# A change to a kernel

A Trainium2 kernel in raw Bass. Each change is traced through the code before it is run; then its result is given, and at the end why.

## The inputs

From the reference program:

~~~python
kernel_name = 'mk_gnn_resnorm_d4_gnn_r32_65c6c1'
~~~

The reference program's inputs, by name, type and shape:

~~~text
x: float32 [3125, 128]
src: int32 [53125]
dst: int32 [53125]
edge_attr_9: float32 [53125, 9]
edge_weight: float32 [53125]
L0_gnn_W_in: float32 [128, 128]
L0_gnn_b_in: float32 [128]
L0_gnn_Wq: float32 [128, 128]
L0_gnn_bq: float32 [128]
L0_gnn_Wk: float32 [128, 128]
L0_gnn_bk: float32 [128]
L0_gnn_Wv: float32 [128, 128]
L0_gnn_bv: float32 [128]
L2_gnn_W: float32 [128, 128]
L2_gnn_att_src: float32 [4, 32]
L2_gnn_att_dst: float32 [4, 32]
L2_gnn_bias: float32 [128]
L2_gnn_gamma: float32 [128]
L2_gnn_beta: float32 [128]
L3_gnn_w0: float32 [32, 1, 32]
L3_gnn_w1: float32 [32, 1, 32]
L3_gnn_w2: float32 [32, 1, 32]
L3_gnn_w3: float32 [32, 1, 32]
L3_gnn_w4: float32 [32, 1, 32]
~~~

## The kernel

This version passes the check below. Parts that the changes do not touch are left out, as marked.

~~~python
import numpy as np
import concourse.bass as bass
from concourse import mybir
from contextlib import ExitStack
F32 = mybir.dt.float32
I32 = mybir.dt.int32
ALU = mybir.AluOpType
ACT = mybir.ActivationFunctionType
AX = mybir.AxisListType.X
P = 128
N = 3125
E = 53125
D = 128
G = 4
GE = G * P
NG = 2 * -(-E // (2 * GE))
EP = NG * GE
TN = -(-N // P)
NC = TN * P
TW = TN + 1
NP = TW * P
PAD_DST = NC - 1
# ... lines 23 to 37 stand in the diff
        size = int(np.prod(shape[1:]))
        bank = self.stack.enter_context(self.nc.psum_tensor(f"{self.name}_{name}", [P, -(-size // 512) * 512], F32))
        dims = " ".join(f"d{k}" for k in range(1, len(shape)))
# ... lines 41 to 47 stand in the diff
    shape = list(ap.shape)
    return ap.unsqueeze(axis).to_broadcast(shape[:axis] + [n] + shape[axis:])
def prepare(nc, d, c):
    with Stage(nc, "prep") as s:
        zeros = s.sb("zeros", [P, NC])
        cur = s.sb("cur", [P, EP // P], I32)
        prv = s.sb("prv", [P, EP // P], I32)
        src = s.sb("src", [P, EP // P], I32)
        brk = s.sb("brk", [P, EP // P])
        key = s.sb("key", [P, EP // P])
        end = s.sb("end", [1, 1])
        iota_i = s.sb("iota_i", [P, P], I32)
        pid_i = s.sb("pid_i", [P, 1], I32)
        loaded, zeroed, made, iotas, ones, moved, brk_ready, key_ready, stored = (
            s.sem(n) for n in ("loaded", "zeroed", "made", "iotas", "ones", "moved", "brk_ready", "key_ready",
# ... lines 63 to 65 left out
        def _(sp):
            sp.dma_start(cur[:], d.dst[1:EP + 1].rearrange("(p c) -> p c", p=P)).then_inc(loaded, 16)
            sp.dma_start(prv[:], d.dst[0:EP].rearrange("(p c) -> p c", p=P)).then_inc(loaded, 16)
            sp.dma_start(src[:], d.src.rearrange("(p c) -> p c", p=P)).then_inc(loaded, 16)
            sp.dma_start(c.bases[:], d.bases).then_inc(loaded, 16)
# ... lines 71 to 75 left out
            sp.dma_start(d.A[TRASH:TRASH + P].rearrange("(p r) -> p r", p=P), zeros[:, 0:1]).then_inc(stored, 16)
            sp.dma_start(d.brk[EP:EP + 1].rearrange("(p r) -> p r", p=1), end[:]).then_inc(stored, 16)
            sp.wait_ge(brk_ready, 1)
            sp.dma_start(d.brk[0:EP].rearrange("(p c) -> p c", p=P), brk[:]).then_inc(stored, 16)
            sp.wait_ge(key_ready, 1)
            sp.dma_start(d.key.rearrange("(p c) -> p c", p=P), key[:]).then_inc(stored, 16)
            sp.wait_ge(loaded, 80)
            sp.wait_ge(stored, 16 * (TN + 4))
        @block.gpsimd
        def _(pool):
            nc.gpsimd.memset(c.ident[:], 1.0).then_inc(ones, 1)
            nc.gpsimd.memset(c.lower[:], 1.0).then_inc(ones, 1)
            nc.gpsimd.iota(iota_i[:], pattern=[[1, P]], base=0, channel_multiplier=0).then_inc(iotas, 1)
            nc.gpsimd.iota(pid_i[:], pattern=[[0, 1]], base=0, channel_multiplier=1).then_inc(iotas, 1)
            pool.wait_ge(ones, 2)
            nc.gpsimd.affine_select(out=c.ident[:], in_=c.ident[:], compare_op=ALU.is_equal, fill=0.0,
                                    base=0, pattern=[[-1, P]], channel_multiplier=1).then_inc(made, 1)
            nc.gpsimd.affine_select(out=c.lower[:], in_=c.lower[:], compare_op=ALU.is_gt, fill=0.0,
                                    base=0, pattern=[[-1, P]], channel_multiplier=1).then_inc(made, 1)
            pool.wait_ge(made, 2)
        @block.vector
        def _(dve):
            nc.vector.memset(zeros[:], 0.0).then_inc(zeroed, 1)
            nc.vector.memset(end[:], -MASK).then_inc(zeroed, 1)
            dve.wait_ge(iotas, 2)
            nc.vector.tensor_copy(c.iota[:], iota_i[:]).then_inc(moved, 1)
            nc.vector.tensor_copy(c.pid[:], pid_i[:]).then_inc(moved, 1)
            dve.wait_ge(loaded, 80)
            nc.vector.tensor_tensor(brk[:], prv[:], cur[:], ALU.subtract).then_inc(moved, 1)
            dve.wait_ge(moved, 3)
            nc.vector.tensor_scalar(c.trash[:], c.pid[:], float(TRASH), None, ALU.add).then_inc(moved, 1)
# ... lines 107 to 110 left out
def node_tables(nc, c, s, loads, fix, w_row, stores, hidden=None, b_row=None):
# ... lines 112 to 119 left out
    loaded, cleared, weights, chained, staged, transposed, xt_ready, hid, ht_ready, multiplied, rows_ready = (
        s.sem(n) for n in ("loaded", "cleared", "weights", "chained", "staged", "transposed", "xt_ready", "hid",
                           "ht_ready", "multiplied", "rows_ready"))
# ... lines 123 to 125 left out
    def _(sp):
# ... lines 127 to 138 left out
        count = [0]
# ... lines 140 to 162 left out
    def _(act):
# ... lines 164 to 172 left out
    def _(pe):
# ... lines 174 to 203 left out
def gat_tables(nc, d, c):
    H, HD = 4, 32
# ... lines 206 to 221 left out
TPW = D + 7 * U
def tensor_tables(nc, d, c):
    C0, C1 = (1 / 64) ** 0.5 / 10 ** 0.5, (3 / 96) ** 0.5 / 10 ** 0.5
    third = 3 ** -0.5
    scale = [C0, C1 * third, C1 * third, C0 * third, C1]
    with Stage(nc, "tpw") as s:
# ... lines 228 to 231 left out
        for i in range(3):
            comp = slice(U + i, P, 3)
            loads += [(v2[comp, i, :], d.w[2]), (sV[comp, 0, i, :], d.w[3]), (sV[comp, 1, i, :], d.w[4])]
        def clear(chain):
            chain(nc.vector.memset(w[:], 0.0))
            chain(nc.vector.memset(v2[:], 0.0))
        def finish(chain):
            chain(nc.vector.tensor_scalar(w[:, 0:U], w[:, 0:U], scale[0], None, ALU.mult))
            chain(nc.vector.tensor_scalar(w[:, U:D].rearrange("p (w i) -> p i w", i=3), v2[:], scale[2], None,
                                          ALU.mult))
            chain(nc.vector.tensor_scalar(sU, sU, scale[1], None, ALU.mult))
# ... lines 243 to 272 stand in the diff
        p_score = s.ps("p_score", [H, GE])
        p_top = s.ps("p_top", [P, G, H])
# ... lines 275 to 488 stand in the diff
        sq = s.sb("sq", [P, TN, D])
        stats = s.sb("stats", [P, 3, TN])
        rows = s.sb("rows", [P, 3, D])
        p_t = [s.ps(f"p_t{k}", [P, 4, P]) for k in range(7)]
        loaded, chained, quotient, flipped, asked, rooted, ended, stored = (
            s.sem(n) for n in ("loaded", "chained", "quotient", "flipped", "asked", "rooted", "ended", "stored"))
        block = s.block()
        quads = [(k, min(k + 4, TN)) for k in range(0, TN, 4)]
        x = c.x[:, 0:TN, :]
        yt, den = c.acc[:, 0, 0:NC], c.acc[:, 1, 0:NC]
        @block.sync
        def _(sp):
            if inner:
                for k in range(3):
                    sp.dma_start(rows[:, k, :], bc(inner[k], 0, P)).then_inc(loaded, 16)
# ... lines 504 to 511 left out
        def _(pe):
            pe.wait_ge(quotient, 1)
            for q, (a, z) in enumerate(quads):
                for t in range(a, z):
                    last = nc.tensor.transpose(p_t[q][:, t - a, :], c.acc[:, 0, t * P:(t + 1) * P], c.ident[:])
                last.then_inc(flipped, 1)
        @block.scalar
        def _(act):
# ... lines 520 to 524 left out
        def _(dve):
            count = [0]
            def chain(instruction):
                count[0] += 1
                instruction.then_inc(chained, 1)
                dve.wait_ge(chained, count[0])
            norms = [0]
            def layernorm():
# ... lines 533 to 538 left out
                nc.vector.tensor_scalar(var, var, 1.0 / D, EPS, ALU.mult, ALU.add).then_inc(asked, 1)
# ... lines 540 to 547 left out
            dve.sem_inc(quotient, 1)
            if inner:
                dve.wait_ge(loaded, 48)
            bias, gamma, beta = (bc(rows[:, k, :], 1, TN) for k in range(3))
            for q, (a, z) in enumerate(quads):
                dve.wait_ge(flipped, q + 1)
                other = bias[:, a:z, :] if inner else x[:, a:z, :]
                chain(nc.vector.tensor_tensor(y[:, a:z, :], p_t[q][:, 0:z - a, :], other, ALU.add))
            if inner:
                layernorm()
                chain(nc.vector.tensor_tensor(y[:], y[:], gamma, ALU.mult))
                chain(nc.vector.tensor_tensor(y[:], y[:], beta, ALU.add))
                chain(nc.vector.tensor_tensor(y[:], y[:], x, ALU.add))
            layernorm()
# ... lines 562 to 574 stand in the diff
        p_h = s.ps("p_h", [P, len(chunks) * CH])
        p_t = s.ps("p_t", [P, 4, P])
# ... lines 577 to 597 stand in the diff
        def _(pe):
            for q, (a, z) in enumerate(quads):
                if q:
                    pe.wait_ge(x01_ready, q)
                for t in range(a, z):
                    last = nc.tensor.transpose(p_t[:, t - a, :], c.x[:, t, :], c.ident[:])
                last.then_inc(x_flipped, 1)
            pe.wait_ge(h_ready, len(quads))
            pe.wait_ge(x01_ready, len(quads))
            pe.wait_ge(kept_in, 16 * KEEP)
# ... lines 608 to 614 stand in the diff
                        last = nc.tensor.matmul(p_h[:, a:z], h[:, k, :], rows[:, a:z], start=k == 0,
                                                stop=k == TN - 1)
                        if k == TN - 1:
                            last.then_inc(block_done, 1)
                    if KEEP <= k < TN - 1:
                        last.then_inc(used[slot], 1)
                    elif k == TN - 1:
                        pe.wait_ge(block_done, (i + 1) * len(chunks))
                        pe.sem_inc(used[slot], 1)
                for q, (a, z) in enumerate(quads):
                    pe.wait_ge(evacuated, i * len(chunks) + (z * P + CH - 1) // CH)
                    pe.wait_ge(h_ready, i * len(quads) + len(quads) + q)
                    for t in range(a, z):
                        last = nc.tensor.transpose(p_t[:, t - a, :], ht[:, t * P:(t + 1) * P], c.ident[:])
                    last.then_inc(flipped, 1)
                pe.wait_ge(h_ready, i * len(quads) + 2 * len(quads))
        @block.vector
        def _(dve):
            for q, (a, z) in enumerate(quads):
                dve.wait_ge(x_flipped, q + 1)
                nc.vector.tensor_scalar(x01[:, a * P:z * P], p_t[:, 0:z - a, :].rearrange("p t n -> p (t n)"),
                                        ALPHA, None, ALU.mult).then_inc(x01_ready, 1)
            with dve.Fori(0, STEPS) as i:
                for n, (a, z) in enumerate(chunks):
                    dve.wait_ge(block_done, i * len(chunks) + (n + 1))
                    nc.vector.scalar_tensor_tensor(ht[:, a:z], p_h[:, a:z], 1.0 - ALPHA, x01[:, a:z], ALU.mult,
                                                   ALU.add).then_inc(evacuated, 1)
        @block.scalar
        def _(act):
            for a, z in quads:
                nc.scalar.copy(h[:, a:z, :], c.x[:, a:z, :]).then_inc(h_ready, 1)
            with act.Fori(0, STEPS) as i:
                for q, (a, z) in enumerate(quads):
                    act.wait_ge(flipped, i * len(quads) + (q + 1))
                    nc.scalar.copy(h[:, a:z, :], p_t[:, 0:z - a, :]).then_inc(h_ready, 1)
def tensor_edges(nc, d, c):
    a, b6, c6 = 10 ** -0.5, 30 ** -0.5, 2 * 30 ** -0.5
    with Stage(nc, "tp") as s:
        two = range(2)
# ... lines 654 to 656 left out
        cols = [s.sb(f"cols{b}", [P, 4 * G], I32) for b in two]
        gat = [s.sb(f"gat{b}", [P, G, TPW]) for b in two]
        off = [s.sb(f"off{b}", [P, G]) for b in two]
        away = s.sb("away", [P, GE])
        pick = [s.sb(f"pick{b}", [P, G, P]) for b in two]
        msg = [s.sb(f"msg{b}", [P, G, 5, P]) for b in two]
        p_sum = [s.ps(f"p_sum{b}", [P, G, P]) for b in two]
        attr_in, passed, chained, offsets, awayed, picked, messages, summed, done = (
            s.sem(n) for n in ("attr_in", "passed", "chained", "offsets", "awayed", "picked", "messages", "summed",
                               "done"))
        ready = [s.sem(f"ready{b}") for b in two]
        gathered = [s.sem(f"gathered{b}") for b in two]
        block = s.block()
        @block.sync
        def _(sp):
# ... lines 672 to 678 left out
        def _(pool):
# ... lines 680 to 688 left out
        def _(act):
# ... lines 690 to 701 left out
        def _(dve):
# ... lines 703 to 718 left out
            with dve.Fori(0, NG // 2) as i:
# ... lines 720 to 741 left out
                for b in two:
                    g = i * 2 + b
                    dve.wait_ge(summed, g + 1)
                    for t in range(G):
                        base = dve.value_load(c.bases[0:1, bass.ds(g * G + t, 1)], min_val=0, max_val=NC - 1)
                        at = c.acc[:, 0, bass.ds(base, P)]
                        nc.vector.tensor_tensor(at, at, p_sum[b][:, t, :], ALU.add).then_inc(done, 1)
                        dve.wait_ge(done, g * G + (2 * G + t + 1))
        @block.tensor
        def _(pe):
            with pe.Fori(0, NG // 2) as i:
                for b in two:
                    g = i * 2 + b
                    pe.wait_ge(picked, g + 1)
                    pe.wait_ge(messages, (g + 1) * 6)
                    for t in range(G):
                        for k in range(5):
                            last = nc.tensor.matmul(p_sum[b][:, t, :], msg[b][:, t, k, :], pick[b][:, t, :],
                                                    start=k == 0, stop=k == 4)
                    last.then_inc(summed, 1)
# ... lines 762 to 764 left out
        self.src = args["src"]
        self.dst = args["dst"]
        self.bases = args["bases"]
        self.cols = args["cols"]
        self.wcol = args["wcol"]
# ... lines 770 to 781 left out
        self.bias = args["bias"]
# ... lines 783 to 787 left out
def build(nc, args, out, upto=12):
# ... lines 789 to 791 left out
    d.A = scratch("A", (NC * NC + P,))
    d.brk = scratch("brk", (EP + 1,))
    d.key = scratch("key", (EP,))
    d.q_rows = scratch("q_rows", (NP, D))
    d.kv_rows = scratch("kv_rows", (NP, 2 * D))
    d.xw_rows = scratch("xw_rows", (NP, D + 4))
    d.dst_rows = scratch("dst_rows", (NP, 4))
    d.tp_rows = scratch("tp_rows", (NP, TPW))
    with Stage(nc, "all") as s:
        c.x = s.sb("x", [P, TW, D])
        c.acc = s.sb("acc", [P, 2, NP])
        c.bases = s.sb("bases", [1, NG * G], I32)
        c.ident = s.sb("ident", [P, P])
        c.lower = s.sb("lower", [P, P])
        c.iota = s.sb("iota", [P, P])
        c.pid = s.sb("pid", [P, 1])
# ... lines 808 to 819 stand in the diff
                 lambda: tensor_edges(nc, d, c),
                 lambda: finish_layer(nc, d, c, "fin3", out=out)]
        for step in steps[:upto]:
            step()
def lay_out(inputs):
    a = {k: np.asarray(v) for k, v in inputs.items()}
    pad = EP - E
    src = np.concatenate([a["src"].astype(np.int32), np.arange(pad, dtype=np.int32)])
    dst = np.concatenate([a["dst"].astype(np.int32), np.full(pad, PAD_DST, np.int32)])
    w = np.concatenate([a["edge_weight"], np.zeros(pad, np.float32)])
# ... lines 830 to 833 left out
    bases = dst[::P]
    after = np.concatenate([dst[1:], np.full(1, NC, np.int32)])
    cols = np.concatenate([by_group(src), by_group(dst), by_group(np.repeat(bases, P)), by_group(after)], axis=2)
# ... lines 837 to 858 left out
~~~

## The check

Each version is built for the chip and then run in the instruction-level simulator with its race detector on. The run must end, and the outputs must be finite and agree with the reference within bounds. A version can fail by a data race, a semaphore race, a deadlock, NaN or inf, wrong values, a read of memory that it has not written, or a refusal by the build. The simulator fills memory that was never written with NaN and refuses most reads of bytes that still belong to an earlier tile. The race detector takes semaphore waits and drains, with what follows from them, as order. Queue order serves between TensorE's matmuls and transposes, except in the row-tile case below; on another engine it does not order a compute instruction's write after an earlier compute instruction's read, whatever the distance. It also counts as data races, when nothing orders them, two engines on one PSUM bank and 32-partition quadrant, reads included; two matmuls from different row tiles of one tiling mode into one bank and quadrant; and two Pool instructions in which different Q7 cores both read or both write the same 16 partitions, the cores being counted from each operand's start partition. A wait on an engine's compute instruction covers its earlier compute instructions. Most reads of SBUF or PSUM bytes last written under another tensor's name are refused, padding included.

## Change 1, to the kernel above

~~~diff
--- before.py
+++ after.py
@@ -23,15 +23,18 @@
 MASK = 1.0e30
 TRASH = NC * NC
 EPS = 1.0e-5
+RING = 4
 STEPS = 10
 ALPHA = 0.1
 class Stage:
     def __init__(self, nc, name):
-        self.nc, self.name, self.stack = nc, name, ExitStack()
+        self.nc, self.name, self.stack, self.sems = nc, name, ExitStack(), []
     def __enter__(self):
         return self
     def __exit__(self, *error):
-        return self.stack.__exit__(*error)
+        closed = self.stack.__exit__(*error)
+        self.nc.clear_and_free_semaphores(self.sems)
+        return closed
     def sb(self, name, shape, dtype=F32):
         return self.stack.enter_context(self.nc.sbuf_tensor(f"{self.name}_{name}", shape, dtype))
     def ps(self, name, shape):
@@ -41,7 +44,8 @@
         sizes = {f"d{k}": shape[k] for k in range(2, len(shape))}
         return bank[0:shape[0], 0:size].rearrange(f"p ({dims}) -> p {dims}", **sizes)
     def sem(self, name):
-        return self.stack.enter_context(self.nc.semaphore(f"{self.name}_{name}"))
+        self.sems.append(self.nc.alloc_semaphore(name=f"{self.name}_{name}"))
+        return self.sems[-1]
     def block(self):
         return self.stack.enter_context(self.nc.Block())
 def bc(ap, axis, n):
@@ -243,30 +247,45 @@
             for n in range(2):
                 chain(nc.vector.tensor_scalar(sV[:, n], sV[:, n], scale[3 + n], None, ALU.mult))
         node_tables(nc, c, s, loads, Fix(clear, finish), w, [(d.tp_rows, 0, TPW)])
-def softmax_edges(nc, d, c, name, H, window, table, V0, acc, scatter):
+def pipeline(engine, slot, ahead, behind=0):
+    first = -(-behind // RING)
+    last = (NG - ahead) // RING
+    for g in range(-ahead, first * RING):
+        slot(g // RING, g % RING)
+    with engine.Fori(first, last) as turn:
+        for place in range(RING):
+            slot(turn, place)
+    for g in range(last * RING, NG + behind):
+        slot(g // RING, g % RING)
+def later(turn, place, k):
+    return turn + (place + k) // RING, (place + k) % RING
+def inside(turn, place):
+    return not isinstance(turn, int) or 0 <= turn * RING + place < NG
+def softmax_edges(nc, d, c, name, H, window, table, V0, scatter):
     dots = H == 8
     WD, TD, HD = window.shape[1], table.shape[1], D // H
+    acc = c.acc
     with Stage(nc, name) as s:
-        two = range(2)
-        cols = [s.sb(f"cols{b}", [P, 4 * G], I32) for b in two]
-        dst_row = [s.sb(f"dst_row{b}", [P, GE], I32) for b in two]
-        brk_row = [s.sb(f"brk_row{b}", [H, GE + 1]) for b in two]
-        win = [s.sb(f"win{b}", [P, G, WD]) for b in two]
-        gat = [s.sb(f"gat{b}", [P, G, TD]) for b in two]
-        off = [s.sb(f"off{b}", [P, 2, G]) for b in two]
+        ring = range(RING)
+        cols = [s.sb(f"cols{b}", [P, 4 * G], I32) for b in ring]
+        dst_row = [s.sb(f"dst_row{b}", [P, GE], I32) for b in ring]
+        brk_row = [s.sb(f"brk_row{b}", [H, GE + 1]) for b in ring]
+        win = [s.sb(f"win{b}", [P, G, WD]) for b in ring]
+        gat = [s.sb(f"gat{b}", [P, G, TD]) for b in ring]
+        off = [s.sb(f"off{b}", [P, 2, G]) for b in ring]
         away = s.sb("away", [P, 2, GE])
-        pick = [s.sb(f"pick{b}", [P, G, P]) for b in two]
-        pick_t = [s.sb(f"pick_t{b}", [P, G, P]) for b in two]
+        pick = [s.sb(f"pick{b}", [P, G, P]) for b in ring]
+        pick_t = [s.sb(f"pick_t{b}", [P, G, P]) for b in ring]
         prod = s.sb("prod", [P, G, D])
-        score = [s.sb(f"score{b}", [P, G, H]) for b in two]
+        score = [s.sb(f"score{b}", [P, G, H]) for b in ring]
         run = s.sb("run", [H, GE])
-        top = [s.sb(f"top{b}", [H, GE]) for b in two]
+        top = [s.sb(f"top{b}", [H, GE]) for b in ring]
         step_up = s.sb("step_up", [H, 1])
         decay = s.sb("decay", [H, 1])
         decay_f = s.sb("decay_f", [P, 1])
         less = s.sb("less", [P, G, H])
         prob = s.sb("prob", [P, G, D])
-        count = [s.sb(f"count{b}", [P, 2, G]) for b in two]
+        count = [s.sb(f"count{b}", [P, 2, G]) for b in ring]
         msg = s.sb("msg", [P, G, D])
         spread = s.sb("spread", [H, P])
         p_exp = s.ps("p_exp", [P, G, WD])
@@ -275,214 +294,256 @@
         p_decay = s.ps("p_decay", [P, 1])
         p_sum = s.ps("p_sum", [P, G, 2, P])
         if scatter:
-            key_row = [s.sb(f"key_row{b}", [P, GE]) for b in two]
-            wcol = [s.sb(f"wcol{b}", [P, G]) for b in two]
+            key_row = [s.sb(f"key_row{b}", [P, GE]) for b in ring]
+            wcol = [s.sb(f"wcol{b}", [P, G]) for b in ring]
             key = s.sb("key", [P, G])
-            same = s.sb("same", [P, G, P])
+            earlier = s.sb("earlier", [P, GE])
+            same = [s.sb(f"same{t}", [P, (t + 1) * P]) for t in range(G)]
             repeats = s.sb("repeats", [P, G])
             first = s.sb("first", [P, G])
             to_f = s.sb("to_f", [P, G])
-            to = [s.sb(f"to{b}", [P, G], I32) for b in two]
-            add = [s.sb(f"add{b}", [P, G]) for b in two]
+            to = [s.sb(f"to{b}", [P, G], I32) for b in ring]
+            add = [s.sb(f"add{b}", [P, G]) for b in ring]
             p_add = s.ps("p_add", [P, G])
-            same_ready, added, targets, added_up = (
-                s.sem(n) for n in ("same_ready", "added", "targets", "added_up"))
-        ready = [s.sem(f"ready{b}") for b in two]
-        gathered = [s.sem(f"gathered{b}") for b in two]
-        (passed, offsets, messages, done, picked, expanded, scored, flipped, topped, lowered, exped, weighed, summed, vec, spread_ready,
-         awayed) = (s.sem(n) for n in ("passed", "offsets", "messages", "done", "picked", "expanded", "scored", "flipped", "topped", "lowered",
-                                       "exped", "weighed", "summed", "vec", "spread_ready", "awayed"))
+            same_ready, added, targets, sums, added_up = (
+                s.sem(n) for n in ("same_ready", "added", "targets", "sums", "added_up"))
+        ready = [s.sem(f"ready{b}") for b in ring]
+        gathered = [s.sem(f"gathered{b}") for b in ring]
+        (passed, began, offsets, awayed, picked, expanded, scored, flipped, topped, topped_t, decayed, decayed_f,
+         lowered, exped, messages, summed, offset_steps, score_steps, top_steps, rescaled, done) = (s.sem(n) for n in (
+             "passed", "began", "offsets", "awayed", "picked", "expanded", "scored", "flipped", "topped",
+             "topped_t", "decayed", "decayed_f", "lowered", "exped", "messages", "summed", "offset_steps",
+             "score_steps", "top_steps", "rescaled", "done"))
         LOADS = (3 + G + (2 if scatter else 0)) * 16
-        VEC = 3 + G + (1 if dots else 5) + (G + 4 if scatter else 0)
+        STARTS = 3 + (2 if scatter else 0)
         pattern = "p t (d h) -> p t d h" if dots else "p t (h d) -> p t h d"
         block = s.block()
         @block.sync
         def _(sp):
-            with sp.Fori(0, NG // 2) as i:
-                for b in two:
-                    g = i * 2 + b
-                    sp.wait_ge(done, g + 1)
-                    sp.dma_start(cols[b][:], d.cols[bass.ds(g, 1), :, :]).then_inc(ready[b], 16)
-                    sp.dma_start(dst_row[b][:], bc(d.dst[bass.ds(g * GE + 1, GE)], 0, P)).then_inc(ready[b], 16)
-                    sp.dma_start(brk_row[b][:], bc(d.brk[bass.ds(g * GE, GE + 1)], 0, H)).then_inc(ready[b], 16)
-                    if scatter:
-                        sp.dma_start(key_row[b][:], bc(d.key[bass.ds(g * GE, GE)], 0, P)).then_inc(ready[b], 16)
-                        sp.dma_start(wcol[b][:], d.wcol[bass.ds(g, 1), :, :]).then_inc(ready[b], 16)
-                    for t in range(G):
-                        base = sp.value_load(c.bases[0:1, bass.ds(g * G + t, 1)], min_val=0, max_val=NC - 1)
-                        sp.dma_start(win[b][:, t, :], window[bass.ds(base, P), :]).then_inc(ready[b], 16)
+            def load(turn, b):
+                if isinstance(turn, int) and turn == 0:
+                    pass
+                else:
+                    sp.wait_ge(done, turn * (RING * G) + (b - RING + 1) * G)
+                g = turn * RING + b
+                sp.dma_start(cols[b][:], d.cols[bass.ds(g, 1), :, :]).then_inc(ready[b], 16)
+                sp.dma_start(dst_row[b][:], bc(d.dst[bass.ds(g * GE + 1, GE)], 0, P)).then_inc(ready[b], 16)
+                sp.dma_start(brk_row[b][:], bc(d.brk[bass.ds(g * GE, GE + 1)], 0, H)).then_inc(ready[b], 16)
+                if scatter:
+                    sp.dma_start(key_row[b][:], bc(d.key[bass.ds(g * GE, GE)], 0, P)).then_inc(ready[b], 16)
+                    sp.dma_start(wcol[b][:], d.wcol[bass.ds(g, 1), :, :]).then_inc(ready[b], 16)
+                for t in range(G):
+                    base = sp.value_load(c.bases[0:1, bass.ds(g * G + t, 1)], min_val=0, max_val=NC - 1)
+                    sp.dma_start(win[b][:, t, :], window[bass.ds(base, P), :]).then_inc(ready[b], 16)
+            for b in ring:
+                load(0, b)
+            with sp.Fori(1, NG // RING) as turn:
+                for b in ring:
+                    load(turn, b)
         @block.gpsimd
         def _(pool):
-            with pool.Fori(0, NG // 2) as i:
-                for b in two:
-                    g = i * 2 + b
-                    pool.wait_ge(ready[b], (i + 1) * LOADS)
+            def gather(turn, b):
+                pool.wait_ge(ready[b], (turn + 1) * LOADS)
+                pool.sem_inc(passed, 1)
+                for t in range(G):
+                    pool.indirect_dma_start(
+                        gat[b][:, t, :], None, table,
+                        bass.IndirectOffsetOnAxis(ap=cols[b][:, t:t + 1], axis=0)).then_inc(gathered[b], 16)
+            def slot(turn, b):
+                if scatter and inside(turn, b):
+                    g = turn * RING + b
+                    pool.wait_ge(targets, g + 1)
+                    pool.wait_ge(sums, g + 1)
                     pool.sem_inc(passed, 1)
                     for t in range(G):
                         pool.indirect_dma_start(
-                            gat[b][:, t, :], None, table,
-                            bass.IndirectOffsetOnAxis(ap=cols[b][:, t:t + 1], axis=0)).then_inc(gathered[b], 16)
-                    if scatter:
-                        pool.wait_ge(targets, (g + 1) * 2)
-                        pool.sem_inc(passed, 1)
-                        for t in range(G):
-                            pool.indirect_dma_start(
-                                d.A.rearrange("(n o) -> n o", o=1),
-                                bass.IndirectOffsetOnAxis(ap=to[b][:, t:t + 1], axis=0),
-                                add[b][:, t:t + 1], None, compute_op=ALU.add).then_inc(added_up, 16)
-                            pool.wait_ge(added_up, (g * G + (t + 1)) * 16)
-                            pool.sem_inc(passed, 1)
+                            d.A.rearrange("(n o) -> n o", o=1),
+                            bass.IndirectOffsetOnAxis(ap=to[b][:, t:t + 1], axis=0),
+                            add[b][:, t:t + 1], None, compute_op=ALU.add).then_inc(added_up, 16)
+                if inside(*later(turn, b, 2)):
+                    gather(*later(turn, b, 2))
+                if scatter and inside(turn, b):
+                    pool.wait_ge(added_up, (turn * RING + (b + 1)) * (G * 16))
+                    pool.sem_inc(passed, 1)
+            pipeline(pool, slot, 2)
         @block.scalar
         def _(act):
-            with act.Fori(0, NG // 2) as i:
-                for b in two:
-                    g = i * 2 + b
-                    act.wait_ge(offsets, (g + 1) * 2)
-                    act.wait_ge(ready[b], (i + 1) * LOADS)
+            def one_hots(turn, b):
+                g = turn * RING + b
+                act.wait_ge(offsets, (g + 1) * 2)
+                act.wait_ge(ready[b], (turn + 1) * LOADS)
+                for t in range(G):
+                    nc.scalar.activation(away[:, 0, t * P:(t + 1) * P], dst_row[b][:, t * P:(t + 1) * P], ACT.Abs,
+                                         bias=off[b][:, 1, t:t + 1]).then_inc(awayed, 1)
+                    nc.scalar.activation(away[:, 1, t * P:(t + 1) * P], c.iota[:], ACT.Abs,
+                                         bias=off[b][:, 0, t:t + 1]).then_inc(awayed, 1)
+                act.wait_ge(awayed, (g + 1) * (2 * G))
+                nc.scalar.activation(pick_t[b][:], away[:, 0, :].rearrange("p (t e) -> p t e", t=G), ACT.Relu,
+                                     scale=-1.0, bias=1.0).then_inc(picked, 1)
+                if dots:
+                    nc.scalar.activation(pick[b][:], away[:, 1, :].rearrange("p (t e) -> p t e", t=G), ACT.Relu,
+                                         scale=-1.0, bias=1.0).then_inc(picked, 1)
+                else:
                     for t in range(G):
-                        nc.scalar.activation(away[:, 0, t * P:(t + 1) * P], dst_row[b][:, t * P:(t + 1) * P], ACT.Abs,
-                                             bias=off[b][:, 1, t:t + 1]).then_inc(awayed, 1)
-                        nc.scalar.activation(away[:, 1, t * P:(t + 1) * P], c.iota[:], ACT.Abs,
-                                             bias=off[b][:, 0, t:t + 1]).then_inc(awayed, 1)
-                    act.wait_ge(awayed, (g + 1) * 2 * G)
-                    nc.scalar.activation(pick_t[b][:], away[:, 0, :].rearrange("p (t e) -> p t e", t=G), ACT.Relu,
-                                         scale=-1.0, bias=1.0).then_inc(picked, 1)
-                    if dots:
-                        nc.scalar.activation(pick[b][:], away[:, 1, :].rearrange("p (t e) -> p t e", t=G), ACT.Relu,
-                                             scale=-1.0, bias=1.0).then_inc(picked, 1)
-                    else:
-                        for t in range(G):
-                            last = nc.scalar.activation(pick[b][:, t, :], away[:, 1, t * P:(t + 1) * P], ACT.Relu,
-                                                        scale=count[b][:, 1, t:t + 1], bias=count[b][:, 0, t:t + 1])
-                        last.then_inc(picked, 1)
-                    act.wait_ge(picked, (g + 1) * 2)
-                    act.wait_ge(topped, g + 1)
-                    nc.scalar.activation(decay[:], step_up[:], ACT.Exp, scale=-1.0).then_inc(exped, 1)
-                    act.wait_ge(lowered, g + 1)
-                    nc.scalar.activation(
-                        prob[:].rearrange(pattern, h=H), bc(less[:], 2, HD) if dots else bc(less[:], 3, HD),
-                        ACT.Exp).then_inc(exped, 1)
+                        last = nc.scalar.activation(pick[b][:, t, :], away[:, 1, t * P:(t + 1) * P], ACT.Relu,
+                                                    scale=count[b][:, 1, t:t + 1], bias=count[b][:, 0, t:t + 1])
+                    last.then_inc(picked, 1)
+                act.wait_ge(picked, (g + 1) * 2)
+            def probabilities(turn, b):
+                act.wait_ge(lowered, turn * RING + (b + 1))
+                nc.scalar.activation(
+                    prob[:].rearrange(pattern, h=H), bc(less[:], 2, HD) if dots else bc(less[:], 3, HD),
+                    ACT.Exp).then_inc(exped, 1)
+            def decays(turn, b):
+                act.wait_ge(topped, turn * RING + (b + 1))
+                nc.scalar.activation(decay[:], step_up[:], ACT.Exp, scale=-1.0).then_inc(decayed, 1)
+            def slot(turn, b):
+                for k, stage in ((0, probabilities), (2, one_hots), (1, decays)):
+                    if inside(*later(turn, b, k)):
+                        stage(*later(turn, b, k))
+            pipeline(act, slot, 2)
         @block.vector
         def _(dve):
-            dve.sem_inc(done, 2)
+            def link(instruction, done_to, turn, b, n, steps):
+                instruction.then_inc(done_to, 1)
+                dve.wait_ge(done_to, turn * (RING * steps) + (b * steps + n))
+            def offset(turn, b):
+                src, dst, base, after = (cols[b][:, k * G:(k + 1) * G] for k in range(4))
+                g = turn * RING + b
+                dve.wait_ge(ready[b], (turn + 1) * LOADS)
+                if not dots:
+                    link(nc.vector.tensor_tensor(count[b][:, 1, :], after, dst, ALU.not_equal), offset_steps, turn, b, 1, 3)
+                    link(nc.vector.tensor_scalar(count[b][:, 0, :], count[b][:, 1, :], 1.0, None, ALU.add),
+                         offset_steps, turn, b, 2, 3)
+                    link(nc.vector.tensor_scalar(count[b][:, 1, :], count[b][:, 0, :], -1.0, None, ALU.mult),
+                         offset_steps, turn, b, 3, 3)
+                nc.vector.tensor_tensor(off[b][:, 0, :], base, dst, ALU.subtract).then_inc(offsets, 1)
+                nc.vector.tensor_scalar(off[b][:, 1, :], base, c.pid[:], -1.0, ALU.add,
+                                        ALU.mult).then_inc(offsets, 1)
+                if scatter:
+                    link(nc.vector.scalar_tensor_tensor(key[:], dst, float(NC), src, ALU.mult, ALU.add), offset_steps, turn, b, 1, 3)
+                    for t in range(G):
+                        nc.vector.scalar_tensor_tensor(
+                            same[t][:], key_row[b][:, 0:(t + 1) * P], key[:, t:t + 1], earlier[:, (G - 1 - t) * P:],
+                            ALU.is_equal, ALU.mult, accum_out=repeats[:, t:t + 1]).then_inc(same_ready, 1)
+                    dve.wait_ge(same_ready, (g + 1) * G)
+                    nc.vector.tensor_scalar(first[:], repeats[:], 0.0, None, ALU.is_equal)
+                    link(nc.vector.tensor_scalar(to_f[:], key[:], c.trash[:], None, ALU.subtract), offset_steps, turn, b, 2, 3)
+                    link(nc.vector.tensor_tensor(to_f[:], to_f[:], first[:], ALU.mult), offset_steps, turn, b, 3, 3)
+                    if isinstance(turn, int) and turn == 0:
+                        pass
+                    else:
+                        dve.wait_ge(gathered[b], turn * (G * 16))
+                    nc.vector.tensor_scalar(to[b][:], to_f[:], c.trash[:], None, ALU.add).then_inc(targets, 1)
+            def total_weight(turn, b):
+                dve.wait_ge(added, turn * RING + (b + 1))
+                nc.vector.tensor_tensor(add[b][:], p_add[:], wcol[b][:], ALU.add).then_inc(sums, 1)
+            def scores(turn, b):
+                g = turn * RING + b
+                dve.wait_ge(gathered[b], (turn + 1) * (G * 16))
+                dve.wait_ge(expanded, g + 1)
+                if dots:
+                    link(nc.vector.tensor_tensor(prod[:], p_exp[:], gat[b][:, :, 0:D], ALU.mult), score_steps, turn, b, 1, 1 if dots else 2)
+                    nc.vector.tensor_reduce(score[b][:], prod[:].rearrange("p t (d h) -> p t h d", h=H), AX,
+                                            ALU.add).then_inc(scored, 1)
+                else:
+                    link(nc.vector.tensor_tensor(prod[:, :, 0:H], p_exp[:], gat[b][:, :, D:D + H], ALU.add),
+                         score_steps, turn, b, 1, 1 if dots else 2)
+                    link(nc.vector.tensor_scalar(prod[:, :, H:2 * H], prod[:, :, 0:H], 0.2, None, ALU.mult),
+                         score_steps, turn, b, 2, 1 if dots else 2)
+                    nc.vector.tensor_tensor(score[b][:], prod[:, :, 0:H], prod[:, :, H:2 * H],
+                                            ALU.max).then_inc(scored, 1)
+            def maxima(turn, b):
+                before = top[(b - 1) % RING][:, GE - 1:GE]
+                dve.wait_ge(flipped, turn * RING + (b + 1))
+                link(nc.vector.tensor_tensor_scan(run[:], brk_row[b][:, 0:GE], p_score[:], before, ALU.add,
+                                                  ALU.max), top_steps, turn, b, 1, 2)
+                link(nc.vector.tensor_tensor_scan(top[b][:, ::-1], brk_row[b][:, GE:0:-1], run[:, ::-1], -MASK,
+                                                  ALU.add, ALU.max), top_steps, turn, b, 2, 2)
+                nc.vector.tensor_scalar(step_up[:], top[b][:, 0:1], before, 0.0, ALU.subtract,
+                                        ALU.max).then_inc(topped, 1)
+            def lower(turn, b):
+                dve.wait_ge(topped_t, turn * RING + (b + 1))
+                nc.vector.tensor_tensor(less[:], score[b][:], p_top[:], ALU.subtract).then_inc(lowered, 1)
+                dve.wait_ge(decayed_f, turn * RING + (b + 1))
+                nc.vector.tensor_copy(decay_f[:], p_decay[:]).then_inc(rescaled, 1)
+            def message(turn, b):
+                dve.wait_ge(exped, turn * RING + (b + 1))
+                nc.vector.tensor_tensor(msg[:], gat[b][:, :, V0:V0 + D], prob[:], ALU.mult).then_inc(messages, 1)
+            def accumulate(turn, b):
+                g = turn * RING + b
+                dve.wait_ge(summed, g + 1)
+                dve.wait_ge(rescaled, g * 2 + 1)
+                for t in range(G):
+                    base = dve.value_load(c.bases[0:1, bass.ds(g * G + t, 1)], min_val=0, max_val=NC - 1)
+                    if t == 0:
+                        at = acc[:, :, bass.ds(base, 1)]
+                        nc.vector.tensor_scalar(at, at, decay_f[:], None, ALU.mult).then_inc(rescaled, 1)
+                        dve.wait_ge(rescaled, (g + 1) * 2)
+                    at = acc[:, :, bass.ds(base, P)]
+                    nc.vector.tensor_tensor(at, at, p_sum[:, t, :, :], ALU.add).then_inc(done, 1)
+                    dve.wait_ge(done, g * G + (t + 1))
+            def slot(turn, b):
+                for k, stage in ((0, lower), (1, scores), (0, message), (2, offset), (1, maxima),
+                                 (2, total_weight if scatter else None), (0, accumulate)):
+                    if stage and inside(*later(turn, b, k)):
+                        stage(*later(turn, b, k))
             heads = c.ident[0:H, 0:H]
             if dots:
                 view, like = spread[:].rearrange("h (d k) -> h d k", k=H), bc(heads, 1, HD)
             else:
                 view, like = spread[:].rearrange("h (k d) -> h k d", k=H), bc(heads, 2, HD)
-            nc.vector.tensor_copy(view, like).then_inc(spread_ready, 1)
-            nc.vector.memset(top[1][:], -MASK).then_inc(spread_ready, 1)
-            nc.vector.memset(acc[:], 0.0).then_inc(spread_ready, 1)
-            dve.wait_ge(spread_ready, 3)
-            with dve.Fori(0, NG // 2) as i:
-                for b in two:
-                    g = i * 2 + b
-                    n = [0]
-                    def step(instruction, wait=True):
-                        n[0] += 1
-                        instruction.then_inc(vec, 1)
-                        if wait:
-                            dve.wait_ge(vec, g * VEC + n[0])
-                    src, dst, base, after = (cols[b][:, k * G:(k + 1) * G] for k in range(4))
-                    dve.wait_ge(ready[b], (i + 1) * LOADS)
-                    if not dots:
-                        step(nc.vector.tensor_tensor(count[b][:, 1, :], after, dst, ALU.not_equal))
-                        step(nc.vector.tensor_scalar(count[b][:, 0, :], count[b][:, 1, :], 1.0, None, ALU.add))
-                        step(nc.vector.tensor_scalar(count[b][:, 1, :], count[b][:, 0, :], -1.0, None, ALU.mult))
-                    nc.vector.tensor_tensor(off[b][:, 0, :], base, dst, ALU.subtract).then_inc(offsets, 1)
-                    nc.vector.tensor_scalar(off[b][:, 1, :], base, c.pid[:], -1.0, ALU.add,
-                                            ALU.mult).then_inc(offsets, 1)
-                    dve.wait_ge(gathered[b], (i + 1) * G * 16)
-                    if scatter:
-                        step(nc.vector.scalar_tensor_tensor(key[:], dst, float(NC), src, ALU.mult, ALU.add))
-                        for t in range(G):
-                            step(nc.vector.scalar_tensor_tensor(
-                                same[:, t, :], key_row[b][:, t * P:(t + 1) * P], key[:, t:t + 1], c.lower[:],
-                                ALU.is_equal, ALU.mult), t == G - 1)
-                        nc.vector.tensor_reduce(repeats[:], same[:], AX, ALU.add).then_inc(same_ready, 1)
-                        dve.wait_ge(same_ready, g + 1)
-                        step(nc.vector.tensor_scalar(first[:], repeats[:], 0.0, None, ALU.is_equal), False)
-                        step(nc.vector.tensor_scalar(to_f[:], key[:], c.trash[:], None, ALU.subtract))
-                        step(nc.vector.tensor_tensor(to_f[:], to_f[:], first[:], ALU.mult))
-                        nc.vector.tensor_scalar(to[b][:], to_f[:], c.trash[:], None, ALU.add).then_inc(targets, 1)
-                        dve.wait_ge(added, g + 1)
-                        nc.vector.tensor_tensor(add[b][:], p_add[:], wcol[b][:], ALU.add).then_inc(targets, 1)
-                    dve.wait_ge(expanded, g + 1)
-                    if dots:
-                        step(nc.vector.tensor_tensor(prod[:], p_exp[:], gat[b][:, :, 0:D], ALU.mult))
-                        nc.vector.tensor_reduce(score[b][:], prod[:].rearrange("p t (d h) -> p t h d", h=H), AX,
-                                                ALU.add).then_inc(scored, 1)
-                    else:
-                        step(nc.vector.tensor_tensor(prod[:, :, 0:H], p_exp[:], gat[b][:, :, D:D + H], ALU.add))
-                        step(nc.vector.tensor_scalar(prod[:, :, H:2 * H], prod[:, :, 0:H], 0.2, None, ALU.mult))
-                        nc.vector.tensor_tensor(score[b][:], prod[:, :, 0:H], prod[:, :, H:2 * H],
-                                                ALU.max).then_inc(scored, 1)
-                    dve.wait_ge(flipped, g + 1)
-                    step(nc.vector.tensor_tensor_scan(run[:], brk_row[b][:, 0:GE], p_score[:],
-                                                      top[1 - b][:, GE - 1:GE], ALU.add, ALU.max))
-                    step(nc.vector.tensor_tensor_scan(top[b][:, ::-1], brk_row[b][:, GE:0:-1], run[:, ::-1],
-                                                      -MASK, ALU.add, ALU.max))
-                    nc.vector.tensor_scalar(step_up[:], top[b][:, 0:1], top[1 - b][:, GE - 1:GE], 0.0,
-                                            ALU.subtract, ALU.max).then_inc(topped, 1)
-                    dve.wait_ge(weighed, 2 * g + 1)
-                    nc.vector.tensor_tensor(less[:], score[b][:],
-                                            p_top[:],
-                                            ALU.subtract).then_inc(lowered, 1)
-                    dve.wait_ge(exped, 2 * g + 2)
-                    nc.vector.tensor_tensor(msg[:], gat[b][:, :, V0:V0 + D], prob[:], ALU.mult).then_inc(messages, 1)
-                    dve.wait_ge(weighed, 2 * g + 2)
-                    step(nc.vector.tensor_copy(decay_f[:], p_decay[:]))
-                    dve.wait_ge(summed, g + 1)
-                    for t in range(G):
-                        base = dve.value_load(c.bases[0:1, bass.ds(g * G + t, 1)], min_val=0, max_val=NC - 1)
-                        if t == 0:
-                            at = acc[:, :, bass.ds(base, 1)]
-                            step(nc.vector.tensor_scalar(at, at, decay_f[:], None, ALU.mult))
-                        at = acc[:, :, bass.ds(base, P)]
-                        instruction = nc.vector.tensor_tensor(at, at, p_sum[:, t, :, :], ALU.add)
-                        if t < G - 1:
-                            step(instruction)
-                        else:
-                            instruction.then_inc(done, 1)
-                            dve.wait_ge(done, g + 3)
-                    assert n[0] == VEC
+            nc.vector.tensor_copy(view, like).then_inc(began, 1)
+            nc.vector.memset(top[RING - 1][:], -MASK).then_inc(began, 1)
+            nc.vector.memset(acc[:], 0.0).then_inc(began, 1)
+            if scatter:
+                nc.vector.memset(earlier[:, 0:GE - P], 1.0).then_inc(began, 1)
+                nc.vector.tensor_copy(earlier[:, GE - P:], c.lower[:]).then_inc(began, 1)
+            dve.wait_ge(began, STARTS)
+            pipeline(dve, slot, 2)
         @block.tensor
         def _(pe):
-            pe.wait_ge(spread_ready, 3)
-            with pe.Fori(0, NG // 2) as i:
-                for b in two:
-                    g = i * 2 + b
-                    pe.wait_ge(ready[b], (i + 1) * LOADS)
-                    pe.wait_ge(picked, g * 2 + 1)
-                    for t in range(G):
-                        last = nc.tensor.matmul(p_exp[:, t, :], pick_t[b][:, t, :], win[b][:, t, :],
-                                                start=True, stop=True)
-                    last.then_inc(expanded, 1)
-                    if scatter:
-                        pe.wait_ge(same_ready, g + 1)
-                        for t in range(G):
-                            last = nc.tensor.matmul(p_add[:, t:t + 1], same[:, t, :], wcol[b][:, t:t + 1],
-                                                    start=True, stop=True)
-                        last.then_inc(added, 1)
-                    pe.wait_ge(scored, g + 1)
-                    for t in range(G):
-                        last = nc.tensor.transpose(p_score[:, t * P:(t + 1) * P], score[b][:, t, :], c.ident[:])
-                    last.then_inc(flipped, 1)
-                    pe.wait_ge(topped, g + 1)
-                    for t in range(G):
-                        last = nc.tensor.matmul(p_top[:, t, :], top[b][:, t * P:(t + 1) * P], c.ident[0:H, 0:H],
-                                                start=True, stop=True)
-                    last.then_inc(weighed, 1)
-                    pe.wait_ge(exped, 2 * g + 1)
-                    nc.tensor.matmul(p_decay[:], spread[:], decay[:], start=True,
-                                     stop=True).then_inc(weighed, 1)
-                    pe.wait_ge(picked, g * 2 + 2)
-                    pe.wait_ge(messages, g + 1)
-                    for t in range(G):
-                        nc.tensor.matmul(p_sum[:, t, 0, :], msg[:, t, :], pick[b][:, t, :], start=True, stop=True)
-                        last = nc.tensor.matmul(p_sum[:, t, 1, :], prob[:, t, :], pick[b][:, t, :],
-                                                start=True, stop=True)
-                    last.then_inc(summed, 1)
+            def expand(turn, b):
+                pe.wait_ge(ready[b], (turn + 1) * LOADS)
+                pe.wait_ge(picked, turn * (RING * 2) + (b * 2 + 2))
+                for t in range(G):
+                    last = nc.tensor.matmul(p_exp[:, t, :], pick_t[b][:, t, :], win[b][:, t, :], start=True,
+                                            stop=True)
+                last.then_inc(expanded, 1)
+            def add_weights(turn, b):
+                pe.wait_ge(same_ready, (turn * RING + (b + 1)) * G)
+                for t in range(G):
+                    for u in range(t, G):
+                        last = nc.tensor.matmul(p_add[:, t:t + 1], same[u][:, t * P:(t + 1) * P],
+                                                wcol[b][:, u:u + 1], start=u == t, stop=u == G - 1)
+                last.then_inc(added, 1)
+            def flip(turn, b):
+                pe.wait_ge(scored, turn * RING + (b + 1))
+                for t in range(G):
+                    last = nc.tensor.transpose(p_score[:, t * P:(t + 1) * P], score[b][:, t, :], c.ident[:])
+                last.then_inc(flipped, 1)
+            def maxima(turn, b):
+                pe.wait_ge(topped, turn * RING + (b + 1))
+                for t in range(G):
+                    last = nc.tensor.matmul(p_top[:, t, :], top[b][:, t * P:(t + 1) * P], c.ident[0:H, 0:H],
+                                            start=True, stop=True)
+                last.then_inc(topped_t, 1)
+                pe.wait_ge(decayed, turn * RING + (b + 1))
+                nc.tensor.matmul(p_decay[:], spread[:], decay[:], start=True, stop=True).then_inc(decayed_f, 1)
+            def sum_up(turn, b):
+                pe.wait_ge(messages, turn * RING + (b + 1))
+                for t in range(G):
+                    nc.tensor.matmul(p_sum[:, t, 0, :], msg[:, t, :], pick[b][:, t, :], start=True, stop=True)
+                    last = nc.tensor.matmul(p_sum[:, t, 1, :], prob[:, t, :], pick[b][:, t, :], start=True,
+                                            stop=True)
+                last.then_inc(summed, 1)
+            def slot(turn, b):
+                for k, stage in ((1, flip), (0, sum_up), (2, add_weights if scatter else None), (1, maxima),
+                                 (2, expand)):
+                    if stage and inside(*later(turn, b, k)):
+                        stage(*later(turn, b, k))
+            pe.wait_ge(began, STARTS)
+            pipeline(pe, slot, 2)
 def finish_layer(nc, d, c, name, divide=None, inner=None, out=None):
     with Stage(nc, name) as s:
         y = s.sb("y", [P, TN, D])
@@ -562,13 +623,13 @@
             chain(nc.vector.tensor_copy(x, y[:]))
             dve.sem_inc(ended, 1)
 def propagate(nc, d, c):
-    RING, KEEP = 4, 5
+    SLOTS, KEEP = 4, 5
     CH = 512
     chunks = [(k, min(k + CH, NC)) for k in range(0, NC, CH)]
-    assert (TN - KEEP) % RING == 0
+    assert (TN - KEEP) % SLOTS == 0
     with Stage(nc, "prop") as s:
         kept = s.sb("kept", [P, KEEP, NC])
-        ring = [s.sb(f"ring{k}", [P, NC]) for k in range(RING)]
+        ring = [s.sb(f"ring{k}", [P, NC]) for k in range(SLOTS)]
         h = s.sb("h", [P, TN, D])
         ht = c.acc[:, 0, 0:NC]
         x01 = s.sb("x01", [P, NC])
@@ -577,21 +638,21 @@
         kept_in, x_flipped, x01_ready, h_ready, evacuated, block_done, flipped, started = (
             s.sem(n) for n in ("kept_in", "x_flipped", "x01_ready", "h_ready", "evacuated", "block_done",
                                "flipped", "started"))
-        landed = [s.sem(f"landed{k}") for k in range(RING)]
-        used = [s.sem(f"used{k}") for k in range(RING)]
+        landed = [s.sem(f"landed{k}") for k in range(SLOTS)]
+        used = [s.sem(f"used{k}") for k in range(SLOTS)]
         block = s.block()
-        turns = (TN - KEEP) // RING
+        turns = (TN - KEEP) // SLOTS
         quads = [(k, min(k + 4, TN)) for k in range(0, TN, 4)]
         A = d.A[0:NC * NC].rearrange("(k p r) -> k p r", k=TN, p=P)
         @block.sync
         def _(sp):
             for k in range(KEEP):
                 sp.dma_start(kept[:, k, :], A[k]).then_inc(kept_in, 16)
-            for k in range(RING):
+            for k in range(SLOTS):
                 sp.sem_inc(used[k], 1)
             with sp.Fori(0, STEPS) as i:
                 for k in range(KEEP, TN):
-                    slot, turn = (k - KEEP) % RING, (k - KEEP) // RING
+                    slot, turn = (k - KEEP) % SLOTS, (k - KEEP) // SLOTS
                     sp.wait_ge(used[slot], i * turns + (turn + 1))
                     sp.dma_start(ring[slot][:], A[k]).then_inc(landed[slot], 16)
         @block.tensor
@@ -608,7 +669,7 @@
             with pe.Fori(0, STEPS) as i:
                 for k in range(TN):
                     if k >= KEEP:
-                        slot, turn = (k - KEEP) % RING, (k - KEEP) // RING
+                        slot, turn = (k - KEEP) % SLOTS, (k - KEEP) // SLOTS
                         pe.wait_ge(landed[slot], (i * turns + (turn + 1)) * 16)
                     rows = kept[:, k, :] if k < KEEP else ring[slot][:]
                     for n, (a, z) in enumerate(chunks):
@@ -808,12 +869,12 @@
         c.trash = s.sb("trash", [P, 1])
         steps = [lambda: prepare(nc, d, c),
                  lambda: attention_tables(nc, d, c),
-                 lambda: softmax_edges(nc, d, c, "attn", 8, d.q_rows, d.kv_rows, D, c.acc, True),
+                 lambda: softmax_edges(nc, d, c, "attn", 8, d.q_rows, d.kv_rows, D, True),
                  lambda: finish_layer(nc, d, c, "fin0", divide=0.0, out=out if upto == 4 else None),
                  lambda: propagate(nc, d, c),
                  lambda: finish_layer(nc, d, c, "fin1", out=out if upto == 6 else None),
                  lambda: gat_tables(nc, d, c),
-                 lambda: softmax_edges(nc, d, c, "gat", 4, d.dst_rows, d.xw_rows, 0, c.acc, False),
+                 lambda: softmax_edges(nc, d, c, "gat", 4, d.dst_rows, d.xw_rows, 0, False),
                  lambda: finish_layer(nc, d, c, "fin2", divide=1e-16, inner=(d.bias, d.gamma, d.beta),
                                       out=out if upto == 9 else None),
                  lambda: tensor_tables(nc, d, c),
~~~

### Trace

1. Hunks in order.
   - Constants: `RING = 4` is global. `Stage` collects semaphores from `alloc_semaphore` and clears them after its stack has closed.
   - `pipeline`, `later`, `inside` are new index helpers.
   - `softmax_edges` buffers go from 2 to 4 copies. `same` becomes four tiles of (t+1)*128 columns, and `earlier` [P, 512] is new.
   - Semaphores are renamed, with new step counters.
   - Sync: loads peel turn 0. Pool: gather runs two groups ahead, and the four scatters lose their separate waits.
   - Scalar, vector and tensor work is split into stages at offsets 0, 1, 2.
   - `propagate` renames RING to SLOTS. Call sites drop `c.acc`.

2. Loop bounds. NG = 2*52 = 104. With `ahead` 2, first = 0 and last = 102//4 = 25. The prologue calls (-1,2) and (-1,3), the loop covers slots 0..99, the tail 100..103. `later(-1,2,2)` is (0,0). The last loop slot reaches 99+2 = 101; slots 100 and 101 reach 102 and 103; 102 reaches 104, which `inside` rejects. Every stage meets each group 0..103 once.

3. Space. Persistent tiles take about 43 KB per partition. The attention stage takes about 95 KB: gat 16384, seven 8 KiB-class rings, same 5120 and the rest. The sum, near 138 KB, is far below 208 KiB. PSUM: exp 1, score 1, top 1, decay 1, sum 2, add 1 = 7 banks.

4. Loads. For group 4*turn+b the wait is `done >= 16*turn + (b-3)*4`. At turn 1, b 0 it is 4, group 0's four increments; at turn 25, b 3 it is 400, group 99's last. `done` of a group follows `summed`, `expanded`, `gathered` and `added`, so every reader of the slot is finished. LOADS is 9*16 = 144 with scatter and 7*16 = 112 without, matching the DMAs issued. The next round on `ready[b]` cannot start before all waiters have passed.

5. Can the engines block each other? In slot s DVE runs lower(s), scores(s+1), message(s), offset(s+2), maxima(s+1), total_weight(s+2), accumulate(s). PE runs flip(s+1), sum_up(s), add_weights(s+2), maxima(s+1), expand(s+2). ACT runs probabilities(s), one_hots(s+2), decays(s+1).
   - flip follows scores; sum_up follows message; add_weights follows offset; PE maxima follows DVE maxima and decays(s+1).
   - DVE's total_weight needs only PE items up to add_weights, whose inputs precede it on DVE. ACT needs lowered(s), then offsets(s+2), then topped(s+1), in DVE's own order.
   - scores(s+1) needs gathered(s+1), issued in Pool slot s-1 after targets and sums of s-1, which DVE made in slot s-3.
   - At s = -2 only offset, total_weight, one_hots, add_weights, expand and gather of group 0 run. No cycle.

6. Single buffers between engines.
   - p_exp: expand(g+1) comes after flip(g), whose `scored` wait covers the DVE read.
   - p_score: flip(g) waits `scored` g+1, after the scans of g-1.
   - p_top and p_decay: PE maxima(g) waits `topped` g+1, after lower(g-1) read both.
   - p_sum: `messages` of g follows accumulate(g-1).
   - p_add: `same_ready` of g follows total_weight(g-1).
   - prob and msg: lower(g) and message(g) come after `summed` of g-1.
   - step_up: maxima(g) comes after DVE waited `decayed_f` of g-1, which follows ACT's read. decay: the same chain through `topped`.
   - less: `exped` g-1 was awaited in message. All close.

7. DVE's own write after read. key, first, repeats and to_f: `link` waits on steps 1, 2 and 3 of each offset cover earlier instructions, and `same_ready` is awaited at 4(g+1). The last reader of to_f is covered by step 1 of the next offset. prod's reduce is covered by the `top_steps` waits. decay_f: accumulate waits 2g+1, then (g+1)*2, before the next copy. The offset count is 3 in both modes, scores 1 or 2, maxima 2; the sums match.

8. to[b] and add[b]. The wait `gathered[b] >= turn*64` names a gather older than the scatter that reads to[b]. Is the overwrite then open? DVE's scores(g-1), earlier in slot g-2, waits for gather(g-1), issued in Pool slot g-3 after `added_up` for g-4 was awaited. So scatter g-4 has landed. The printed wait adds nothing and is met already, at 0 for turn 0; gather(g) itself can only raise the count further. Closed by `dve.wait_ge(gathered[b], (turn + 1) * (G * 16))` in scores.

9. Duplicate arithmetic. `earlier[:, (G-1-t)*P:]` is ones for t*128 columns, then `lower`, which is 1 where q < p. So same[t][p,q] marks equal keys at earlier edges of the whole group. The accumulator sums them into repeats. p_add column t sums same[u] against wcol[:, u] for u = t..3, the later equals' weights. Each column's accumulation ends before the next `start`, so clearing the bank's bits is harmless. Keys stay below 2^24. The result equals the full weight at the first edge.

10. The four scatters. Each does an accumulate into d.A, and the wait is now once per group at 64 more. The Trainium skill's DMA page warns that an accumulate reads and later writes, and that another accumulate on the same bytes in between is lost. Are the targets disjoint? Real cells: yes, since a key is kept once per group. Trash cells: `to = (key - trash) * first + trash`, with trash = TRASH + p. Two repeated edges with the same p and different t both go to A[TRASH+p], unordered. Values there are never used: A is read only as `d.A[0:NC * NC]`. A detector working on real addresses sees this only if one group of 512 holds two repeats on one partition; one working on the whole operand would see it everywhere. Repeats should be sparse if the sources are spread over 3125 nodes, but neither the draw nor the detector's treatment of indirect targets is printed. The matter stays possible.

11. Start values. top[3] is set to -MASK and is group 0's `before`; STARTS is 5 or 3, matching the increments. `earlier` is fully written and awaited. Group 0 reads nothing unwritten. ACT's first reads, of c.iota and DMA'd or offset data, come after its first waits are met.

12. ACT. away is refilled only after `picked` (g+1)*2, and `awayed` grows by 8 per group. pick[b] of g-4 was last read before `done` of g-4, which gates ready(g). Closed.

13. Stage exit. The stack closes the block first, then the semaphores are cleared. What the builder puts at block exit, and how it takes the empty list of stage "all", is not printed; no fault follows from the lines. The `propagate` renames are consistent.

14. Weighing. Counts, slots, banks and values all close. The riskiest new access is the group of four unordered accumulates: real cells are separated by `first` over the whole group, and the next group by `pool.wait_ge(added_up, ...)`. Only the trash cells can coincide, which would surface as a data race rather than as values. A pass is somewhat more likely than that race.

Verdict before the run: it passes the check (chance of passing: 60 in 100).

### Result

The version failed with a semaphore race.

~~~text
SemaphoreRace: SP (I-135) waits for semaphore $101 qkv_cleared >= 1 but is not ordered after Pool (I-130) (cleared it to 0), which can make it false again: on hardware the wait may pass before that, after it, or never.
~~~

## Trying a fix

SP's instruction I-135 waits for semaphore $101, named `qkv_cleared`, to reach 1. Pool's I-130 clears $101 to 0, and nothing orders that clear before SP's wait. In the changed `Stage.__exit__`, the stack closes the block first, then `clear_and_free_semaphores(self.sems)` clears and frees the numbers. After `prep`, the `qkv` stage likely receives $101 again. The block's closing order can only cover what precedes it, so the late clear on Pool leaves SP free to enter the next stage. The change set this off by replacing the `nc.semaphore` contexts. A repair that keeps clearing and reusing these numbers must order every engine that uses them next after the clear. A barrier behind it in `__exit__` does so once for all stages; extra waits inside `qkv` would leave the later stages open.

~~~diff
--- before.py
+++ after.py
@@ -35,4 +35,5 @@
         closed = self.stack.__exit__(*error)
         self.nc.clear_and_free_semaphores(self.sems)
+        self.nc.all_engine_barrier()
         return closed
     def sb(self, name, shape, dtype=F32):
~~~

The barrier places Pool's clear before every engine's next stage, so neither a wait nor an increment on a reused number can meet it. It adds no tile and no stage count. The race stood early, before `softmax_edges` could be judged. There the four accumulating scatters without waits between them may still race on a shared trash cell, and the accumulated `repeats` is untested. Those hidden risks weigh more than the barrier. Chance of passing: 66 in 100.

The patched version passed the check.

The run confirms that a barrier behind the clear removes the semaphore race and that no further fault shows under the check, the four scatters and `repeats` included; it was not run on a chip. It cures the fault. It gives up any overlap of the next stage's start with Pool's clear. Stage "all" collects no semaphores, so its barrier is order beyond need. What `nc.semaphore` did at exit is not printed. No other place needs mending.

## Why change 1 failed

A semaphore id that is cleared and handed on needs the clear ordered before every increment of its next user, and before every wait of that user that the old count could meet, on each engine. The rule comes from the message. The Trainium skill's overview supports it: engines have their own instruction streams and synchronize only through semaphores. A chip could lose an increment and hang, or pass early on an old count. Before the change the `nc.semaphore` contexts held these ids, and that version passed.

The trace in hindsight. Step 13 went wrong in one clause. Its order, "The stack closes the block first, then the semaphores are cleared", is right, but "no fault follows from the lines" is false. It did not ask what follows the clear. In the failing version the clear is followed by `return closed`, and nothing printed orders another engine's first wait after it. Step 14 then ranked the scatters as the riskiest access without weighing this one.

Step 10 left the unordered scatters open as possible. The patched version keeps them and passed, so the check found no race there on the drawn inputs. Step 8 holds: DVE runs scores(g-1) before offset(g) in slot g-2, and gather(g-1) follows the `added_up` wait for g-4.

To carry over. When a change starts clearing and reusing semaphores between stages, check what orders every wait and increment of an id's next user, in whichever stage takes it, after the clear, not only what orders the clear after the old stage's waits.
